# A change to a kernel

A Trainium2 kernel in raw Bass for eight cores. Each change is traced through the code before it is run; then its result is given, and at the end why.

## The inputs

From the reference program:

~~~python
kernel_name = 'mk_decoder_postln_d2_seqx_r8_5637a0'
~~~

The reference program's inputs, by name, type and shape, before any split over the cores:

~~~text
x: float32 [32, 64, 128]
ctx_1024: float32 [32, 64, 128]
mask_BxS2_bf1: bool [32, 64]
L0_attn_Wq: float32 [128, 128]
L0_attn_bq: float32 [128]
L0_attn_Wk: float32 [128, 128]
L0_attn_bk: float32 [128]
L0_attn_Wv: float32 [128, 128]
L0_attn_bv: float32 [128]
L0_xattn_Wq: float32 [128, 128]
L0_xattn_bq: float32 [128]
L0_xattn_Wk: float32 [128, 128]
L0_xattn_bk: float32 [128]
L0_xattn_Wv: float32 [128, 128]
L0_xattn_bv: float32 [128]
L0_xattn_Wo: float32 [128, 128]
L0_xattn_bo: float32 [128]
L0_ffn_Wq: float32 [128, 128]
L0_ffn_bq: float32 [128]
L0_ffn_Wk: float32 [128, 128]
L0_ffn_bk: float32 [128]
L0_ffn_Wv: float32 [128, 128]
L0_ffn_bv: float32 [128]
L0_ffn_Wo: float32 [128, 128]
L0_ffn_bo: float32 [128]
L0_ffn_Wg: float32 [128, 8]
L0_ffn_bg: float32 [8]
L0_ffn_W1: float32 [8, 128, 512]
L0_ffn_b1: float32 [8, 512]
L0_ffn_W2: float32 [8, 512, 128]
L0_ffn_b2: float32 [8, 128]
L1_attn_w_qkv: float32 [128, 384]
L1_attn_b_qkv: float32 [384]
L1_attn_w_out: float32 [128, 128]
L1_attn_b_out: float32 [128]
L1_xattn_Wq: float32 [128, 128]
L1_xattn_bq: float32 [128]
L1_xattn_Wk: float32 [128, 128]
L1_xattn_bk: float32 [128]
L1_xattn_Wv: float32 [128, 128]
L1_xattn_bv: float32 [128]
L1_xattn_Wo: float32 [128, 128]
L1_xattn_bo: float32 [128]
L1_xattn_g0: float32 [128]
L1_xattn_b0: float32 [128]
L1_xattn_g1: float32 [128]
L1_xattn_b1: float32 [128]
L1_ffn_router_w: float32 [8, 128]
L1_ffn_w_gate: float32 [8, 256, 128]
L1_ffn_w_up: float32 [8, 256, 128]
L1_ffn_w_down: float32 [8, 128, 256]
~~~

## The kernel

This version passes the check below. Parts that the changes do not touch are left out, as marked.

~~~python
from contextlib import ExitStack
import concourse.bass as bass
from concourse import mybir
F32 = mybir.dt.float32
F16 = mybir.dt.float16
BF16 = mybir.dt.bfloat16
U8 = mybir.dt.uint8
ALU = mybir.AluOpType
ACT = mybir.ActivationFunctionType
AX = mybir.AxisListType.X
P = 128
D = 128
SEQ = 64
BATCH = 32
CORES = 8
CORE_SEQS = BATCH // CORES
TOKENS = CORE_SEQS * SEQ
TILES = TOKENS // P
PAIR = P // SEQ
HEADS = 16
HD = D // HEADS
GROUPS = 4
GH = HEADS // GROUPS
HALF = HEADS // 2 * SEQ
VW = HD + 1
E = 8
D0 = 512 // P
F1 = 256 // P
INNER = (D0, F1)
BANK = 512
RING = 4
HIDDEN = 6
Y_RING = (2, 4)
BIASES, BIASED = 8, 3
LAG = 4
EPS = 1e-5
MHA_SCALE = float(HD) ** -0.5
ONE_SCALE = float(D) ** -0.5
ROPE_SCALE = 0.125
MASKED = -1e8
ATT = [["0q", "0k", "0v", "row 0v"],
# ... lines 42 to 45 left out
def att_width(name):
    return E if "gate" in name else D
W_OF = {}
W_PARTS = [0]
for part in ATT:
    at = W_PARTS[-1]
# ... lines 52 to 55 left out
W_ATT = W_PARTS[-1]
# ... lines 57 to 61 left out
W_MIX = W_DN1 + E * F1 * D
LOAD, PART = 2048, 512
COLS = ["0q", "0k", "0q partner", "0k partner", "m0k", "m2k", "m0q", "m1q", "m2q", "1q", "1k", "m1k", "m0v", "m1v"]
C_OF = {name: n for n, name in enumerate(COLS)}
C_B1 = len(COLS)
N_COLS = C_B1 + E * D0
K_ID, K_ROPE, K_BLOCK = 0, P, P + SEQ
K_SIGN = K_BLOCK + GH
K_IOTA = K_SIGN + 1
K_ROPE_Q = K_IOTA + E
N_CONST = K_ROPE_Q + SEQ
H_X, H_CONST = 0, TOKENS
H_COLS = H_CONST + N_CONST
N_HEAD = H_COLS + N_COLS
CLOCK = {"start": (5, 0), "x0T": (1, 1), "v0": (2, 2), "o0": (1, 1), "v2ctx": (3, 3), "xT": (1, 1), "m0.o": (0, 0),
         "m1.o": (0, 0), "m2.o": (0, 8), "oT": (2, 0), "m2.oT": (2, 2), "m0.w": (1, 5), "m1.w": (1, 5), "v1": (4, 1), "o1": (1, 1), "w1": (1, 1),
         "zT": (1, 1), "m2.w": (0, 4), "x6T": (1, 1), "y": (6, 4), "s": (0, 3)}
NORMS = [(0, "lb.var"), (0, "lb.a"), (1, "lb.stats"), (1, "lb.var"), (1, "lb.a"), (0, "lb"), (1, "lb"), (0, "l4.var"), (0, "l4.ve"), (1, "l4.ve")]
NORM_CLOCK = 2
class Signal:
    def __init__(self, sem, steps, inc=1):
        self.sem, self.steps, self.inc, self.given = sem, list(steps), inc, 0
        self.value = {x: (n + 1) * inc for n, x in enumerate(self.steps)}
        assert len(self.value) == len(self.steps)
    def after(self, step):
        return self.sem, self.value[step]
    def done(self, step):
        assert self.steps[self.given] == step, (self.steps[self.given], step)
        self.given += 1
        return self.sem, self.inc
def in_quarters(i, hb):
    return i == 1 and hb == 1
def by_head(i, hb):
    return i == 0 and hb == 0
def tensor_steps(i):
    first = ["x0T", "qk0", "v0", "ctxT", "s0", "kctx", "pT0", "o0", "v2ctx"]
    heads = {m: [f"m{m}.xT", f"m{m}.q"] + ["m1.k", "m1.v"] * (m == 1) + ["m2.qt"] * (m == 2) + [f"m{m}.sA", f"m{m}.s", f"m{m}.pT0"]
             + [f"m{m}.pT1a"] * in_quarters(i, 1) + [f"m{m}.pT1", f"m{m}.o", f"m{m}.oT", f"m{m}.w"] for m in range(3)}
    second = ["x2T", "qk1", "v1", "s1", "pT1", "o1", "w1", "zT", "g0", "gT", "gb"]
    return first + heads[0] + second + heads[1] + heads[2] + ["x6T", "g1"]
def scalar_steps(i):
    first = ["x0T", "ctxT", "p0", "k2", "pT0"]
    heads = {m: [f"m{m}.xT", f"m{m}.q"] + ["m1.v"] * (m == 1) + [f"m{m}.p0"] + [f"m{m}.p1a"] * in_quarters(i, 1) + [f"m{m}.p1", f"m{m}.pt0"]
             + [f"m{m}.pt1b"] * in_quarters(i, 1) + [f"m{m}.oT"] for m in range(3)}
    norm = {n: [f"{n}.ln", f"{n}.rstd"] for n in ("l0", "l1", "l2", "l3")}
    second = ["x2T", "q1", "p1", "pT1", "o1", "zT", "z16", "g0", "gT"]
    return (first + norm["l0"] + heads[0] + norm["l1"] + second + norm["l2"] + heads[1] + norm["l3"] + heads[2]
            + ["gelu", "x16", "x6T"])
def vector_steps(i):
    def norm(n, pool=False, affine=False):
        return [f"{n}.stats", f"{n}.var"] + [f"{n}.ve"] * pool + [f"{n}.a"] * affine + [n]
    first = ["q0", "k0", "v0", "nm0", "k0ctx", "vctx", "rec0", "y0"]
    heads = {m: ["m1.kbd"] * (m == 1) + ["m2.qt"] * (m == 2) + [f"m{m}.mx0"] + [f"m{m}.sc0"] * (not by_head(i, 0)) + [f"m{m}.mx1"]
             + ([f"m{m}.sc1a", f"m{m}.sc1", f"m{m}.pt1a"] if in_quarters(i, 1) else [f"m{m}.sc1", f"m{m}.pt1"])
             + [f"m{m}.den", f"m{m}.o"] + ["m2.oq"] * (m == 2) for m in range(3)}
    second = ["k1", "v1", "xb", "nm1", "rec1", "z", "z16", "gnm", "grec", "gates0", "yx", "yb"]
    return (first + norm("l0") + ["v2ctx"] + heads[0] + norm("l1") + second + norm("l2") + heads[1] + norm("l3")
            + heads[2] + norm("la", True, True) + ["m2.shift", "m2.y"] + norm("lb", True, True) + norm("l4", True)
            + ["x16"] + norm("l5", True))
def pool_steps():
    return ["k0", "k2", "la", "lb", "l4", "l5"]
def build(nc, t):
    ctx = ExitStack()
    with ctx:
        def sb(name, shape, dt=F32):
            return ctx.enter_context(nc.sbuf_tensor(name, shape, dt))
        def sem(name):
            return ctx.enter_context(nc.semaphore(name))
# ... lines 130 to 136 left out
        first_row16 = sb("first_row16", [P, SEQ], BF16)
# ... lines 138 to 145 left out
        amask = sb("amask", [P, TILES, P], BF16)
# ... lines 147 to 149 left out
        xT = sb("xT", [P, TILES, P])
# ... lines 151 to 153 left out
        qT = sb("qT", [P, TILES, P])
        kT = sb("kT", [P, TILES, P])
        kbd = [sb(f"kbd{m}", [P, TILES, GH, P]) for m in range(3)]
        vpad = [sb(f"vpad{m}", [P, TILES, PAIR, HEADS // 2, 2, VW]) for m in range(3)]
        v1 = sb("v1", [SEQ, TILES, PAIR, D])
        probs = sb("probs", [P, TILES, 2, HALF])
# ... lines 160 to 164 left out
        qt = sb("qt", [P, TILES, D])
        mx = sb("mx", [P, TILES, 2, HEADS // 2])
        rden = sb("rden", [P, TILES, HEADS])
        sm = sb("sm", [P, TILES, 4])
        stats = sb("stats", [P, TILES, 6])
        mv = sb("mv", [P, TILES, 2])
        ve = sb("ve", [P, TILES, 1])
        rstd = sb("rstd", [P, TILES, 1])
        ge = sb("ge", [P, TILES, E])
        gates = sb("gates", [P, 2, TILES, E])
        gatesT = sb("gatesT", [E, TILES, P])
        gw = sb("gw", [P, 12, TILES, E])
        gm = sb("gm", [P, 8, TILES])
        x16 = sb("x16", [P, 2, 2, TOKENS], F16)
        h32 = sb("h32", [P, HIDDEN, TOKENS])
        h16 = sb("h16", [P, HIDDEN, 2, TOKENS], F16)
        banks = {x: [ctx.enter_context(nc.psum_tensor(f"bank_{x}{i}", [P, BANK], F32)) for i in range(TILES)] for x in "abcx"}
        head_in, ctx_in = sem("head_in"), sem("ctx_in")
        watt_in = [sem(f"watt_in{n}") for n in range(len(W_PARTS) - 1)]
        mask_in, b2_in, stored = sem("mask_in"), sem("b2_in"), sem("stored")
        loads = [0, 2, 1, 3] + list(range(W_GA1 // LOAD, W_MIX // LOAD))
        hi_loads = [n for n in loads if n < W_DN1 // LOAD]
        parts = ([x for e in range(E) for x in (W_UP0 // PART + e, W_DN0 // PART + e)]
                 + [x for c in range((W_UP1 - W_GA1) // PART) for x in (W_GA1 // PART + c, W_UP1 // PART + c)])
        wmix32_in = [sem(f"wmix32_in{n}") for n in loads]
        wmix_hi_in = {n: sem(f"wmix_hi_in{n}") for n in hi_loads}
        filled, rotated, masked, idle_filled = sem("filled"), sem("rotated"), sem("masked"), sem("idle_filled")
        wmix_lo = Signal(sem("wmix_lo"), parts)
        pe_did = [Signal(sem(f"tensor_did{i}"), tensor_steps(i)) for i in range(TILES)]
        act_did = [Signal(sem(f"scalar_did{i}"), scalar_steps(i)) for i in range(TILES)]
        dve_did = [Signal(sem(f"vector_did{i}"), vector_steps(i)) for i in range(TILES)]
        pool_did = [Signal(sem(f"pool_did{i}"), pool_steps()) for i in range(TILES)]
# ... lines 197 to 212 left out
        def h32_after(c):
            return (h32_by_vector if c in h32_by_vector.value else h32_by_scalar).after(c)
        def column(f, n):
            return n if f else n // D0 * D0 + (0, 2, 1, 3)[n % D0]
        def used_after(c):
            f, n = c
            return h_used.after(c) if c in h_used.value else y_full.after((f, n // INNER[f]))
        def lockstep(chain):
            live = [chain(i) for i in range(TILES)]
            while live:
                live = [c for c in live if next(c, "ended") != "ended"]
# ... lines 224 to 226 left out
        def weight(name):
            return watt[:, W_OF[name]:W_OF[name] + att_width(name)]
        def parity(ap, u):
            return ap.rearrange("p (j u i) -> p u j i", u=2, i=HD)[:, u]
        def row(name):
            return weight("row " + name)
        def col(name):
            return cols[:, C_OF[name]:C_OF[name] + 1]
        def at_bank(x, i, a=0, n=P):
            return banks[x][i][:, a:a + n]
        def scores(i, hb):
            return banks["ab"[hb]][i][:].rearrange("p (h k) -> p h k", k=SEQ)
        def attended(i):
            return at_bank("b", i, 0, HEADS * VW).rearrange("p (h w) -> p h w", h=HEADS)
        def up_bank(n):
            return banks["ab"[n % 2]][n % RING // 2]
        def y_bank(f, e):
            n = e % Y_RING[f]
            return banks["x"][n][:, 0:TOKENS] if n < 2 else banks["c"][n - 2][:, TOKENS:2 * TOKENS]
        def by_seq(ap):
            return ap.rearrange("p (s k) -> p s k", s=PAIR)
        def blocks(ap):
            return ap.unsqueeze(1).broadcast_to([P, GH, P])
        block_mask = kc[:, K_BLOCK:K_BLOCK + GH].unsqueeze(2).broadcast_to([P, GH, P])
        @block.sync
        def _(sp):
            sp.dma_start(head[:], t["head"]).then_inc(head_in, 16)
            sp.dma_start(cs[:].rearrange("p t d -> p (t d)"), t["ctx"]).then_inc(ctx_in, 16)
            at = slice(W_PARTS[1], W_PARTS[2])
            sp.dma_start(watt[:, at], t["watt"][:, at]).then_inc(watt_in[1], 16)
# ... lines 257 to 266 left out
        def _(pe):
            mm = nc.tensor.matmul
            def transpose(out, src, n=P):
                return nc.tensor.transpose(out, src, kc[0:n, K_ID:K_ID + n])
            def prod3(out, left, right, first=True, last=True, check=False):
                mm(out, left(0), right(0), start=first, stop=False, skip_group_check=check)
                mm(out, left(0), right(1), start=False, stop=False, skip_group_check=check)
                return mm(out, left(1), right(0), start=False, stop=last, skip_group_check=check)
            def keep_clock(step, i, x="a"):
                for _ in range(CLOCK[step][i]):
                    mm(banks[x][i][:], idle[:, 0:P], idle[:], start=True, stop=True)
            def project(out, name, src):
                return mm(out, weight(name), src, start=True, stop=True)
            def with_bias(out, name):
                mm(out, first_row[:], row(name), start=True, stop=False)
            def project_tokens(out, src, name):
                return mm(out, src, weight(name), start=True, stop=True)
            def values_of(out, name, src):
                for b in range(PAIR):
                    for u in range(2):
                        last = mm(out[64 * u:64 * u + 64, b * 64:(b + 1) * 64], src[:, b * SEQ:(b + 1) * SEQ], parity(weight(name), u),
                                  start=True, stop=True)
                return last
            def single(i, a):
                pe.wait_ge(*act_did[i].after("x2T" if a else "x0T"))
                if a == 0:
                    pe.wait_ge(rotated, 1)
# ... lines 294 to 323 left out
                for b in range(PAIR):
                    at = slice(b * SEQ, (b + 1) * SEQ)
                    if a:
                        last = mm(at_bank("x", i)[:, at], v1[:, i, b], p1T[:, i, at], start=True, stop=True)
                    else:
                        last = mm(at_bank("x", i)[at], p1T[:, i, at], v1[:, i, b], start=True, stop=True)
                last.then_inc(*pe_did[i].done(f"o{a}"))
                keep_clock(f"o{a}", i)
                yield
                if a == 0:
                    pe.wait_ge(*act_did[i].after("k2"))
                    values_of(at_bank("c", i, 2 * P), "m2v", k2T[:, i]).then_inc(*pe_did[i].done("v2ctx"))
                    keep_clock("v2ctx", i)
                else:
                    pe.wait_ge(*act_did[i].after("o1"))
                    project_tokens(at_bank("c", i), oT[:, i], "1o").then_inc(*pe_did[i].done("w1"))
                    keep_clock("w1", i)
                yield
            def mha(i, m, normed):
                pe.wait_ge(*dve_did[i].after(normed))
                transpose(at_bank("x", i), xs[:, i]).then_inc(*pe_did[i].done(f"m{m}.xT"))
                keep_clock("xT", i)
                yield
                pe.wait_ge(*act_did[i].after(f"m{m}.xT"))
                project(at_bank("x", i, P), f"m{m}q", xT[:, i]).then_inc(*pe_did[i].done(f"m{m}.q"))
                if m == 1:
                    project(at_bank("c", i), "m1k", xT[:, i]).then_inc(*pe_did[i].done("m1.k"))
                if m == 2:
                    mm(at_bank("c", i), xT[:, i], weight("m2q"), start=True, stop=True).then_inc(*pe_did[i].done("m2.qt"))
                if m == 0:
                    pe.wait_ge(masked, 4)
                    pe.wait_ge(*dve_did[i].after("vctx"))
                    for hb in range(2):
                        for b in range(PAIR):
                            at = slice(b * SEQ, (b + 1) * SEQ)
                            mm(banks["ab"[hb]][i][at, :], first_row16[:], amask[:, i, at].unsqueeze(1).broadcast_to([P, HEADS // 2, SEQ]),
                               start=True, stop=False, skip_group_check=True)
                yield
                def score(groups, step):
                    for g in groups:
                        rows = slice(32 * g, 32 * g + 32)
                        for b in range(PAIR):
                            at = slice(b * SEQ, (b + 1) * SEQ)
                            last = mm(at_bank("ab"[g // 2], i, g % 2 * 256, 256)[at], qT[rows, i, at], kbd[m][rows, i, :, at],
                                      start=m > 0, stop=m > 0 or g % 2 == 1, skip_group_check=m == 0)
                    last.then_inc(*pe_did[i].done(f"m{m}.{step}"))
                pe.wait_ge(*act_did[i].after(f"m{m}.q"))
                if m == 1:
                    values_of(at_bank("x", i, 3 * P), "m1v", xT[:, i]).then_inc(*pe_did[i].done("m1.v"))
                pe.wait_ge(*(dve_did[i].after("m1.kbd") if m == 1 else pool_did[i].after(f"k{m}")))
                score((0, 2), "sA")
                pe.wait_ge(*pe_did[i].after(f"m{m}.sA"))
                score((1, 3), "s")
                if i:
                    for j in range(TILES):
                        if m == 1:
                            pe.wait_ge(*act_did[j].after("m1.v"))
                        with_bias(at_bank("x", j, 2 * P), f"m{m}o")
                        if m < 2:
                            mm(at_bank("x", j, 2 * P), xT[:, j], kc[:, K_ID:K_ID + P], start=False, stop=False)
                    if m != 1:
                        pe.wait_ge(*dve_did[i].after("m2.qt" if m else "v2ctx"))
                    keep_clock("s", i, "c")
                yield
                def transposed(hb):
                    pe.wait_ge(*act_did[i].after(f"m{m}.p{hb}a" if in_quarters(i, hb) else f"m{m}.p{hb}"))
                    for j in range(4):
                        if in_quarters(i, hb) and j == 2:
                            pe.wait_ge(*act_did[i].after(f"m{m}.p1"))
                        last = transpose(at_bank("c", 0, j * P) if in_quarters(i, hb) and j > 1 else at_bank("ca"[hb], i, j * P),
                                         probs[:, i, hb, j * P:(j + 1) * P])
                        if in_quarters(i, hb) and j == 1:
                            last.then_inc(*pe_did[i].done(f"m{m}.pT1a"))
                    last.then_inc(*pe_did[i].done(f"m{m}.pT{hb}"))
                def attend(hb):
                    if hb == 0:
                        pe.wait_ge(*act_did[i].after(f"m{m}.pt0"))
                    else:
                        pe.wait_ge(*dve_did[i].after(f"m{m}.pt1a" if in_quarters(i, hb) else f"m{m}.pt1"))
                    for j in range(4):
                        if in_quarters(i, hb) and j == 2:
                            pe.wait_ge(*act_did[i].after(f"m{m}.pt1b"))
                        for b in range(PAIR):
                            last = mm(at_bank("b", i, (4 * hb + j) * 2 * VW, 2 * VW)[64 * b:64 * b + 64], pt[:, i, hb, j * P + b * SEQ:j * P + (b + 1) * SEQ],
                                      vpad[m][:, i, b, 4 * hb + j].rearrange("p u w -> p (u w)"), start=True, stop=True)
                    if hb == 1:
                        last.then_inc(*pe_did[i].done(f"m{m}.o"))
                        keep_clock(f"m{m}.o", i)
                transposed(0)
                transposed(1)
                if i == 0:
                    attend(0)
                yield
                if i:
                    attend(0)
                attend(1)
                yield
                pe.wait_ge(*dve_did[i].after("la" if m == 2 else f"m{m}.o"))
                transpose(at_bank("c", i), zs[:, i] if m == 2 else os_[:, i].rearrange("p h d -> p (h d)")).then_inc(*pe_did[i].done(f"m{m}.oT"))
                keep_clock("m2.oT" if m == 2 else "oT", i)
                if m < 2:
                    yield
                pe.wait_ge(*act_did[i].after(f"m{m}.oT"))
                mm(at_bank("x", i, 2 * P), oT[:, i], weight(f"m{m}o"), start=False, stop=True).then_inc(*pe_did[i].done(f"m{m}.w"))
                keep_clock(f"m{m}.w", i)
                yield
            def before_mixture0(i):
# ... lines 431 to 433 left out
                pe.wait_ge(head_in, 16)
                transpose(at_bank("x", i), xs[:, i]).then_inc(*pe_did[i].done("x0T"))
                keep_clock("x0T", i)
                pe.wait_ge(watt_in[0], 16)
                yield
                yield from single(i, 0)
                pe.wait_ge(filled, 3)
                pe.wait_ge(watt_in[2], 16)
                yield from mha(i, 0, "l0")
# ... lines 443 to 452 left out
                with_bias(at_bank("c", i, P, E), "gate")
                mm(at_bank("c", i, P, E), xT[:, i], weight("gate 0"), start=False, stop=True).then_inc(*pe_did[i].done("g0"))
                yield
            def gate_biases(i):
                pe.wait_ge(*dve_did[i].after("gates0"))
                transpose(at_bank("c", i, 3 * P)[0:E], gates[:, 0, i]).then_inc(*pe_did[i].done("gT"))
                yield
            def add_gate_biases(i):
                pe.wait_ge(*act_did[i].after("gT"))
                pe.wait_ge(b2_in, 16)
                mm(at_bank("c", i), gatesT[:, i], b2[:], start=True, stop=True).then_inc(*pe_did[i].done("gb"))
                yield
            def before_mixture1(i):
# ... lines 466 to 468 left out
                if i == 0:
                    for j, step in NORMS:
                        pe.wait_ge(*dve_did[j].after(step))
                        for _ in range(NORM_CLOCK):
                            mm(banks["a"][0][:], idle[:, 0:P], idle[:], start=True, stop=True)
# ... lines 474 to 477 left out
            def gate_scores(i):
                pe.wait_ge(*act_did[i].after("x6T"))
                mm(at_bank("c", i, P, E), xT[:, i], weight("gate 1"), start=True, stop=True).then_inc(*pe_did[i].done("g1"))
                yield
            def mixture(f):
# ... lines 483 to 535 left out
        def _(act):
            go = nc.scalar.activation
            def copied(i, step, dst, src):
                act.wait_ge(*pe_did[i].after(step))
                go(dst, src, ACT.Copy).then_inc(*act_did[i].done(step))
            def norm(i, name):
                act.wait_ge(*dve_did[i].after(f"{name}.var"))
                go(ve[:, i], mv[:, i, 1:2], ACT.Ln, bias=eps[:]).then_inc(*act_did[i].done(f"{name}.ln"))
                act.wait_ge(*act_did[i].after(f"{name}.ln"))
                go(rstd[:, i], ve[:, i], ACT.Exp, scale=-0.5).then_inc(*act_did[i].done(f"{name}.rstd"))
                yield
            def softmax(i, a):
                act.wait_ge(*dve_did[i].after(f"nm{a}"))
                go(p1[:, i], at_bank("x", i, 3 * P, SEQ), ACT.Exp, bias=sm[:, i, 1:2],
                   accum_out=sm[:, i, 2:3]).then_inc(*act_did[i].done(f"p{a}"))
                yield
                if a == 0:
                    act.wait_ge(*pe_did[i].after("kctx"))
                    go(k2T[:, i], at_bank("c", i, P), ACT.Identity, bias=col("m2k")).then_inc(*act_did[i].done("k2"))
                copied(i, f"pT{a}", p1T[:, i], at_bank("a", i, 2 * P)[0:SEQ])
                yield
            def mha(i, m):
                copied(i, f"m{m}.xT", xT[:, i], at_bank("x", i))
                yield
                act.wait_ge(*pe_did[i].after(f"m{m}.q"))
                act.wait_ge(rotated, 3)
                go(qT[:, i], at_bank("x", i, P), ACT.Identity, bias=qcol[:, m:m + 1], scale=MHA_SCALE).then_inc(*act_did[i].done(f"m{m}.q"))
                yield
                if m == 1:
                    act.wait_ge(*pe_did[i].after("m1.v"))
                    for u in range(2):
                        at = slice(64 * u, 64 * u + 64)
                        last = go(vpad[1][at, i, :, :, u, 0:HD], at_bank("x", i, 3 * P)[at].rearrange("p (b j d) -> p b j d", b=PAIR, d=HD), ACT.Copy)
                    last.then_inc(*act_did[i].done("m1.v"))
                    yield
                def exp(hb):
                    if by_head(i, hb):
                        act.wait_ge(*dve_did[i].after(f"m{m}.mx{hb}"))
                        for h in range(HEADS // 2):
                            last = go(probs[:, i, hb, h * SEQ:(h + 1) * SEQ], scores(i, hb)[:, h], ACT.Exp, bias=mx[:, i, hb, h:h + 1])
                    elif in_quarters(i, hb):
                        act.wait_ge(*dve_did[i].after(f"m{m}.sc{hb}a"))
                        go(probs[:, i, hb, 0:256], probs[:, i, hb, 0:256], ACT.Exp).then_inc(*act_did[i].done(f"m{m}.p{hb}a"))
                        act.wait_ge(*dve_did[i].after(f"m{m}.sc{hb}"))
                        last = go(probs[:, i, hb, 256:512], probs[:, i, hb, 256:512], ACT.Exp)
                    else:
                        act.wait_ge(*dve_did[i].after(f"m{m}.sc{hb}"))
                        last = go(probs[:, i, hb], probs[:, i, hb], ACT.Exp)
                    last.then_inc(*act_did[i].done(f"m{m}.p{hb}"))
                exp(0)
                exp(1)
                act.wait_ge(*pe_did[i].after(f"m{m}.pT0"))
                go(pt[:, i, 0], banks["c"][i][:], ACT.Copy).then_inc(*act_did[i].done(f"m{m}.pt0"))
                if in_quarters(i, 1):
                    act.wait_ge(*pe_did[i].after(f"m{m}.pT1"))
                    go(pt[:, i, 1, 256:512], banks["c"][0][:, 256:512], ACT.Copy).then_inc(*act_did[i].done(f"m{m}.pt1b"))
                if m == 2 and i == TILES - 1:
                    nc.scalar.preload_act_table_set("gelu_and_others")
                yield
                if m < 2:
                    act.wait_ge(*pe_did[i].after(f"m{m}.oT"))
                    go(oT[:, i], at_bank("c", i), ACT.Identity, bias=col(f"m{m}v")).then_inc(*act_did[i].done(f"m{m}.oT"))
                    yield
                else:
                    copied(i, f"m{m}.oT", oT[:, i], at_bank("c", i))
            def before_mixture0(i):
# ... lines 602 to 605 left out
                yield from softmax(i, 0)
                act.wait_ge(filled, 3)
                yield from norm(i, "l0")
                yield from mha(i, 0)
# ... lines 610 to 613 left out
                act.wait_ge(rotated, 3)
                go(qT[:, i], at_bank("x", i, P), ACT.Identity, bias=col("1q"), scale=ONE_SCALE).then_inc(*act_did[i].done("q1"))
                yield
                yield from softmax(i, 1)
                copied(i, "o1", oT[:, i], at_bank("x", i))
                yield
                copied(i, "zT", xT[:, i], at_bank("x", i))
                go(x16[:, 0, 0, i * P:(i + 1) * P], at_bank("x", i), ACT.Copy).then_inc(*act_did[i].done("z16"))
                yield
                act.wait_ge(*dve_did[i].after("gnm"))
                go(ge[:, i], at_bank("c", i, P, E), ACT.Exp, bias=sm[:, i, 1:2], accum_out=sm[:, i, 2:3]).then_inc(*act_did[i].done("g0"))
                yield
            def gate_biases(i):
                copied(i, "gT", gatesT[:, i], at_bank("c", i, 3 * P)[0:E])
                yield
            def before_mixture1(i):
# ... lines 630 to 632 left out
                yield from mha(i, 2)
                act.wait_ge(*pe_did[i].after("m2.w"))
                go(ys[:, i], at_bank("x", i, 2 * P), ACT.Gelu).then_inc(*act_did[i].done("gelu"))
                if i == TILES - 1:
                    nc.scalar.preload_act_table_set("silu_and_others")
                yield
                act.wait_ge(*pe_did[i].after("x6T"))
                go(x16[:, 1, 0, i * P:(i + 1) * P], at_bank("x", i), ACT.Copy).then_inc(*act_did[i].done("x16"))
                yield
                act.wait_ge(*dve_did[i].after("x16"))
                copied(i, "x6T", xT[:, i], at_bank("x", i))
                yield
            def mixture0():
                for n in range(E * D0):
# ... lines 647 to 651 left out
                    if c in hi_done.value:
                        go(h16[:, n % HIDDEN, 0], up_bank(n)[:, 0:TOKENS], ACT.Relu, bias=bias).then_inc(*hi_done.done(c))
                    else:
                        go(h32[:, n % HIDDEN], up_bank(n)[:, 0:TOKENS], ACT.Relu, bias=bias).then_inc(*h32_by_scalar.done(c))
                    if n == BIASES:
                        lockstep(gate_biases)
            def mixture1():
                for n in range(E * F1):
                    c = (1, n)
                    act.wait_ge(*up_full.after(c))
                    if n >= HIDDEN:
                        act.wait_ge(*used_after((1, n - HIDDEN)))
                    go(h32[:, n % HIDDEN], up_bank(n)[:, 0:TOKENS], ACT.Silu).then_inc(*silu_done.done(c))
                    if n == 4:
                        act.wait_ge(*gate_link.after(12))
                        go(gw[:, 2:4], gw[:, 0:2], ACT.Tanh, scale=0.5).then_inc(gate_tanh, 1)
            def weights(n):
                at = slice(W_PARTS[n], W_PARTS[n + 1])
                act.dma_start(watt[:, at], t["watt"][:, at]).then_inc(watt_in[n], 16)
# ... lines 671 to 681 left out
        def _(dve):
            v = nc.vector
            tt, stt = v.tensor_tensor, v.scalar_tensor_tensor
            def norm_stats(i, name, src):
                v.bn_stats(stats[:, i], src).then_inc(*dve_did[i].done(f"{name}.stats"))
                dve.wait_ge(*dve_did[i].after(f"{name}.stats"))
                v.bn_aggr(mv[:, i], stats[:, i]).then_inc(*dve_did[i].done(f"{name}.var"))
            def norm(i, name, src, pool=False, gain=None, shift=None, dst=None):
                dst = xs[:, i] if dst is None else dst
                norm_stats(i, name, src)
# ... lines 692 to 697 left out
                yield
                dve.wait_ge(*(pool_did[i].after(name) if pool else act_did[i].after(f"{name}.rstd")))
                if gain is None:
                    last = v.tensor_scalar(dst, src, mv[:, i, 0:1], rstd[:, i], ALU.subtract, ALU.mult)
# ... lines 702 to 705 left out
                yield
            def place_values(i, m, src, step):
                for u in range(2):
                    at = slice(64 * u, 64 * u + 64)
                    last = v.tensor_copy(vpad[m][at, i, :, :, u, 0:HD], src[at].rearrange("p (b j d) -> p b j d", b=PAIR, d=HD))
                last.then_inc(*dve_did[i].done(step))
            def single(i, a):
                dve.wait_ge(*pe_did[i].after(f"qk{a}"))
# ... lines 714 to 725 left out
                dve.wait_ge(*pe_did[i].after(f"s{a}"))
                v.reduce_max(sm[:, i, 1:2], at_bank("x", i, 3 * P, SEQ), AX, negate=True).then_inc(*dve_did[i].done(f"nm{a}"))
                yield
                if a == 0:
# ... lines 730 to 736 left out
            def mask():
                seqs = (lambda ap: ap.rearrange("p t (s k) -> p (t s) k", s=PAIR))
                dve.wait_ge(mask_in, 16)
                v.tensor_copy(kmask[:].rearrange("p t k -> p (t k)"), kmask8[:]).then_inc(masked, 1)
                dve.wait_ge(masked, 1)
                v.reduce_max(seq_any[:], seqs(kmask[:]), AX).then_inc(masked, 1)
                dve.wait_ge(masked, 2)
                tt(seqs(ctx_low[:]), seqs(kmask[:]), seq_any[:].unsqueeze(2).broadcast_to([P, TILES * PAIR, SEQ]), ALU.subtract).then_inc(masked, 1)
                dve.wait_ge(masked, 3)
                v.tensor_scalar(amask[:], ctx_low[:], -MASKED, None, ALU.mult).then_inc(masked, 1)
            def context(i):
                dve.wait_ge(masked, 4)
                dve.wait_ge(*pe_did[i].after("kctx"))
                stt(k0T[:, i], at_bank("b", i, P), col("m0k"), kmask[:, i], ALU.add, ALU.mult).then_inc(*dve_did[i].done("k0ctx"))
                dve.wait_ge(filled, 3)
                place_values(i, 0, at_bank("b", i, 2 * P), "vctx")
                yield
            def mha(i, m):
                if m == 1:
                    dve.wait_ge(*pe_did[i].after("m1.k"))
                    stt(kbd[1][:, i], blocks(at_bank("c", i)), col("m1k"), block_mask, ALU.add, ALU.mult).then_inc(*dve_did[i].done("m1.kbd"))
                if m == 2:
                    dve.wait_ge(*pe_did[i].after("m2.qt"))
                    dve.wait_ge(rotated, 4)
                    tt(qt[:, i], at_bank("c", i), row("m2q"), ALU.add).then_inc(*dve_did[i].done("m2.qt"))
                yield
                def shifted(hb, h0, h1):
                    at = slice(h0, h1)
                    return tt(probs[:, i, hb].rearrange("p (h k) -> p h k", k=SEQ)[:, at], scores(i, hb)[:, at],
                              mx[:, i, hb, at].unsqueeze(2).broadcast_to([P, h1 - h0, SEQ]), ALU.add)
                dve.wait_ge(*pe_did[i].after(f"m{m}.s"))
                for hb in range(2):
                    v.reduce_max(mx[:, i, hb], scores(i, hb), AX, negate=True).then_inc(*dve_did[i].done(f"m{m}.mx{hb}"))
                    if by_head(i, hb):
                        continue
                    dve.wait_ge(*dve_did[i].after(f"m{m}.mx{hb}"))
                    if in_quarters(i, hb):
                        shifted(hb, 0, 4).then_inc(*dve_did[i].done(f"m{m}.sc{hb}a"))
                        shifted(hb, 4, 8).then_inc(*dve_did[i].done(f"m{m}.sc{hb}"))
                    else:
                        shifted(hb, 0, 8).then_inc(*dve_did[i].done(f"m{m}.sc{hb}"))
                yield
                if in_quarters(i, 1):
                    dve.wait_ge(*pe_did[i].after(f"m{m}.pT1a"))
                    v.tensor_copy(pt[:, i, 1, 0:256], at_bank("a", i, 0, 256)).then_inc(*dve_did[i].done(f"m{m}.pt1a"))
                else:
                    dve.wait_ge(*pe_did[i].after(f"m{m}.pT1"))
                    v.tensor_copy(pt[:, i, 1], banks["a"][i][:]).then_inc(*dve_did[i].done(f"m{m}.pt1"))
                yield
                if m == 2 and i:
                    yield
                dve.wait_ge(*pe_did[i].after(f"m{m}.o"))
                v.reciprocal(rden[:, i], attended(i)[:, :, HD]).then_inc(*dve_did[i].done(f"m{m}.den"))
                dve.wait_ge(*dve_did[i].after(f"m{m}.den"))
                tt(os_[:, i], attended(i)[:, :, 0:HD], rden[:, i].unsqueeze(2).broadcast_to([P, HEADS, HD]), ALU.mult).then_inc(*dve_did[i].done(f"m{m}.o"))
                yield
            def residual(i, m, name):
                dve.wait_ge(*pe_did[i].after(f"m{m}.w"))
                yield from norm(i, name, at_bank("x", i, 2 * P))
            def before_mixture0(i):
                yield from single(i, 0)
                dve.wait_ge(*pe_did[i].after("o0"))
                stt(at_bank("x", i, 2 * P), at_bank("x", i), sm[:, i, 3:4], xs[:, i], ALU.mult, ALU.add).then_inc(*dve_did[i].done("y0"))
                dve.wait_ge(*dve_did[i].after("y0"))
                yield from norm(i, "l0", at_bank("x", i, 2 * P))
                dve.wait_ge(*pe_did[i].after("v2ctx"))
                place_values(i, 2, at_bank("c", i, 2 * P), "v2ctx")
                yield from mha(i, 0)
# ... lines 805 to 814 left out
                dve.wait_ge(*pe_did[i].after("g0"))
                v.reduce_max(sm[:, i, 1:2], at_bank("c", i, P, E), AX, negate=True).then_inc(*dve_did[i].done("gnm"))
                yield
            def gates0(i):
                dve.wait_ge(*act_did[i].after("g0"))
                v.reciprocal(sm[:, i, 3:4], sm[:, i, 2:3]).then_inc(*dve_did[i].done("grec"))
                dve.wait_ge(*dve_did[i].after("grec"))
                v.tensor_scalar(gates[:, 0, i], ge[:, i], sm[:, i, 3:4], None, ALU.mult).then_inc(*dve_did[i].done("gates0"))
                yield
            def residuals(i):
                tt(ys[:, i], zs[:, i], xs[:, i], ALU.add).then_inc(*dve_did[i].done("yx"))
                yield
            def add_biases(i):
                dve.wait_ge(*pe_did[i].after("gb"))
                dve.wait_ge(*y_read.after((0, BIASED - 1)))
                tt(ys[:, i], ys[:, i], at_bank("c", i), ALU.add).then_inc(*dve_did[i].done("yb"))
                yield
# ... lines 832 to 849 left out
            def mixture0():
                inner = D0
                for n in range(E * D0 + LAG):
# ... lines 853 to 855 left out
                    if c in h32_by_vector.value:
                        bias = cols[:, C_B1 + column(0, n):C_B1 + column(0, n) + 1]
                        dve.wait_ge(*hi_done.after(c))
                        if n >= HIDDEN:
                            dve.wait_ge(*used_after((0, n - HIDDEN)))
                        v.tensor_scalar(h32[:, n % HIDDEN], up_bank(n)[:, 0:TOKENS], bias, 0.0, ALU.add, ALU.max).then_inc(*h32_by_vector.done(c))
                    if n >= LAG and (n - LAG) % inner == inner - 1:
                        weigh(0, (n - LAG) // inner)
                        if (n - LAG) // inner == BIASED - 1:
                            lockstep(add_biases)
            def gates1():
# ... lines 867 to 870 left out
                def spread(ap):
                    return ap.unsqueeze(2).broadcast_to([P, TILES, E])
                def first_of(vals, top, c, onehot, n):
                    tt(onehot, vals, spread(top), ALU.is_equal).then_inc(*gate_link.done(n))
                    dve.wait_ge(*gate_link.after(n))
                    stt(tmp, onehot, -float(E), iota, ALU.mult, ALU.add).then_inc(*gate_link.done(n + 1))
                    dve.wait_ge(*gate_link.after(n + 1))
                    yield
                    v.tensor_reduce(c, tmp, AX, ALU.min).then_inc(*gate_link.done(n + 2))
                    dve.wait_ge(*gate_link.after(n + 2))
                    tt(onehot, tmp, spread(c), ALU.is_equal).then_inc(*gate_link.done(n + 3))
                    dve.wait_ge(*gate_link.after(n + 3))
                    yield
# ... lines 884 to 888 left out
                v.reduce_max(m1, lg, AX)
                stt(ab, lg, -1.0, lg, ALU.mult, ALU.max).then_inc(*gate_link.done(1))
                dve.wait_ge(*gate_link.after(1))
                yield
                yield from first_of(lg, m1, c1, one1, 2)
                tt(t1, lg, spread(m1), ALU.subtract)
                stt(masked, one1, -1e30, lg, ALU.mult, ALU.add).then_inc(*gate_link.done(6))
                dve.wait_ge(*gate_link.after(6))
                v.reduce_max(m2, masked, AX)
                tt(k1, ab, spread(m1), ALU.max).then_inc(*gate_link.done(7))
                dve.wait_ge(*gate_link.after(7))
                yield
                yield from first_of(masked, m2, c2, one2, 8)
                tt(t2, masked, spread(m2), ALU.subtract)
                tt(k2, ab, spread(m2), ALU.max).then_inc(*gate_link.done(12))
                dve.wait_ge(*gate_link.after(12))
                stt(k1, k1, -0.02, t1, ALU.mult, ALU.is_le)
# ... lines 906 to 919 left out
                yield
                v.reduce_sum(gm[:, 4:6], kept, AX).then_inc(*gate_link.done(17))
                dve.wait_ge(*gate_link.after(17))
                yield
# ... lines 924 to 945 left out
            def before_mixture1(i):
# ... lines 947 to 954 left out
                flat = os_[:, i].rearrange("p h d -> p (h d)")
                dve.wait_ge(*dve_did[i].after("m2.o"))
                tt(flat, flat, qt[:, i], ALU.add).then_inc(*dve_did[i].done("m2.oq"))
                dve.wait_ge(*dve_did[i].after("m2.oq"))
                yield from norm(i, "la", flat, pool=True, gain=row("g0"), shift=row("b0"), dst=zs[:, i])
                if i == 0:
                    yield
                tt(cs[:, i], xs[:, i], row("b1"), ALU.add).then_inc(*dve_did[i].done("m2.shift"))
                dve.wait_ge(*act_did[i].after("gelu"))
                tt(ys[:, i], ys[:, i], zs[:, i], ALU.add).then_inc(*dve_did[i].done("m2.y"))
                dve.wait_ge(*dve_did[i].after("m2.y"))
                yield from norm(i, "lb", ys[:, i], pool=True, gain=row("g1"), shift=cs[:, i], dst=ys[:, i])
                dve.wait_ge(*dve_did[i].after("lb"))
# ... lines 968 to 972 left out
            def leave(i):
                dve.wait_ge(*y_read.after((1, E - 1)))
                yield from norm(i, "l5", ys[:, i], pool=True)
# ... lines 976 to 993 left out
        def _(pool):
            g = nc.gpsimd
            def split(n):
                down = W_DN0 // PART <= n < W_GA1 // PART
                at = slice(n * PART, n * PART + (PART // 2 if down else PART))
                pool.wait_ge(wmix32_in[n * PART // LOAD], 16)
                pool.wait_ge(wmix_hi_in[n * PART // LOAD], 16)
                g.tensor_tensor(wmix[:, 1, at], wmix32[:, at], wmix[:, 0, at], ALU.subtract).then_inc(*wmix_lo.done(n))
            def key_blocks(i, m):
                pool.wait_ge(*(act_did[i].after("k2") if m else dve_did[i].after("k0ctx")))
                g.tensor_tensor(kbd[m][:, i], blocks((k2T if m else k0T)[:, i]), block_mask, ALU.mult).then_inc(*pool_did[i].done(f"k{m}"))
            def power(i, name):
                pool.wait_ge(*dve_did[i].after(f"{name}.ve"))
                g.tensor_tensor(rstd[:, i], ve[:, i], half[:], ALU.pow).then_inc(*pool_did[i].done(name))
            def lo(f, n):
                c = (f, n)
                pool.wait_ge(*hi_done.after(c))
                pool.wait_ge(*h32_after(c))
                g.tensor_tensor(h16[:, n % HIDDEN, 1], h32[:, n % HIDDEN], h16[:, n % HIDDEN, 0], ALU.subtract).then_inc(*lo_done.done(c))
            def load_hi(n):
                into, of = (x[:, n * LOAD:(n + 1) * LOAD].rearrange("p (e k) -> p e k", k=PART) for x in (wmix[:, 0], t["wmix"]))
                half_of = PART // 2 if W_DN0 // LOAD <= n < W_GA1 // LOAD else PART
                pool.dma_start(into[:, :, 0:half_of], of[:, :, 0:half_of]).then_inc(wmix_hi_in[n], 16)
# ... lines 1017 to 1064 left out
    bias = {"0q": f["L0_attn_bq"], "0k": f["L0_attn_bk"], "0v": f["L0_attn_bv"],
            "m1q": bqkv[0:D], "m1k": bqkv[D:2 * D], "m1v": bqkv[2 * D:], "m1o": f["L1_attn_b_out"]}
# ... lines 1067 to 1071 left out
        bias[x] = f[f"L1_xattn_{x}"]
# ... lines 1073 to 1076 left out
    def att(name):
        return np.broadcast_to(bias[name[4:]][None], (P, att_width(name))) if name.startswith("row ") else proj[name]
# ... lines 1079 to 1101 left out
    def by_tile(a):
        return a.reshape(TILES, P, D).transpose(1, 0, 2).reshape(P, TOKENS)
# ... lines 1104 to 1109 left out
def kernel(**inputs):
    import numpy as np
    import concourse.bacc as bacc
    from concourse.bass_utils import run_bass_kernel_spmd
    nc = bacc.Bacc("TRN2", target_bir_lowering=False, num_devices=CORES)
    cores = [{"in_" + name: np.ascontiguousarray(a) for name, a in core.items()} for core in _arrays(inputs)]
    t = {name[3:]: nc.dram_tensor(name, a.shape, mybir.dt.from_np(a.dtype), kind="ExternalInput").ap() for name, a in cores[0].items()}
    t["out"] = nc.dram_tensor("out", (TOKENS, D), F32, kind="ExternalOutput").ap()
    build(nc, t)
    r = run_bass_kernel_spmd(nc, cores, core_ids=list(range(CORES)))
    return np.concatenate([core["out"].reshape(CORE_SEQS, SEQ, D) for core in r.results], axis=0)
~~~

## The check

Each version is built for the chip and then run in the instruction-level simulator with its race detector on. The run must end, and the outputs must be finite and agree with the reference within bounds. A version can fail by a data race, a semaphore race, a deadlock, NaN or inf, wrong values, a read of memory that it has not written, or a refusal by the build. The simulator fills memory that was never written with NaN and refuses most reads of bytes that still belong to an earlier tile. The race detector takes semaphore waits and drains, with what follows from them, as order. Queue order serves between TensorE's matmuls and transposes, except in the row-tile case below; on another engine it does not order a compute instruction's write after an earlier compute instruction's read, whatever the distance. It also counts as data races, when nothing orders them, two engines on one PSUM bank and 32-partition quadrant, reads included; two matmuls from different row tiles of one tiling mode into one bank and quadrant; and two Pool instructions in which different Q7 cores both read or both write the same 16 partitions, the cores being counted from each operand's start partition. A wait on an engine's compute instruction covers its earlier compute instructions. Most reads of SBUF or PSUM bytes last written under another tensor's name are refused, padding included.

## Change 1, to the kernel above

~~~diff
--- before.py
+++ after.py
@@ -73,7 +73,7 @@
 H_X, H_CONST = 0, TOKENS
 H_COLS = H_CONST + N_CONST
 N_HEAD = H_COLS + N_COLS
-CLOCK = {"start": (5, 0), "x0T": (1, 1), "v0": (2, 2), "o0": (1, 1), "v2ctx": (3, 3), "xT": (1, 1), "m0.o": (0, 0),
+CLOCK = {"start": (5, 0), "x0T": (1, 1), "v0": (2, 2), "o0": (1, 1), "xT": (1, 1), "m0.o": (0, 0),
          "m1.o": (0, 0), "m2.o": (0, 8), "oT": (2, 0), "m2.oT": (2, 2), "m0.w": (1, 5), "m1.w": (1, 5), "v1": (4, 1), "o1": (1, 1), "w1": (1, 1),
          "zT": (1, 1), "m2.w": (0, 4), "x6T": (1, 1), "y": (6, 4), "s": (0, 3)}
 NORMS = [(0, "lb.var"), (0, "lb.a"), (1, "lb.stats"), (1, "lb.var"), (1, "lb.a"), (0, "lb"), (1, "lb"), (0, "l4.var"), (0, "l4.ve"), (1, "l4.ve")]
@@ -95,7 +95,7 @@
     return i == 0 and hb == 0
 def tensor_steps(i):
     first = ["x0T", "qk0", "v0", "ctxT", "s0", "kctx", "pT0", "o0", "v2ctx"]
-    heads = {m: [f"m{m}.xT", f"m{m}.q"] + ["m1.k", "m1.v"] * (m == 1) + ["m2.qt"] * (m == 2) + [f"m{m}.sA", f"m{m}.s", f"m{m}.pT0"]
+    heads = {m: [f"m{m}.xT", f"m{m}.q"] + ["m1.k", "m1.v"] * (m == 1) + ["m2.qt"] * (m == 2) + [f"m{m}.sA"] + [f"m{m}.sB"] * by_head(i, 0) + [f"m{m}.s", f"m{m}.pT0"]
              + [f"m{m}.pT1a"] * in_quarters(i, 1) + [f"m{m}.pT1", f"m{m}.o", f"m{m}.oT", f"m{m}.w"] for m in range(3)}
     second = ["x2T", "qk1", "v1", "s1", "pT1", "o1", "w1", "zT", "g0", "gT", "gb"]
     return first + heads[0] + second + heads[1] + heads[2] + ["x6T", "g1"]
@@ -178,7 +178,9 @@
         x16 = sb("x16", [P, 2, 2, TOKENS], F16)
         h32 = sb("h32", [P, HIDDEN, TOKENS])
         h16 = sb("h16", [P, HIDDEN, 2, TOKENS], F16)
-        banks = {x: [ctx.enter_context(nc.psum_tensor(f"bank_{x}{i}", [P, BANK], F32)) for i in range(TILES)] for x in "abcx"}
+        pair = ctx.enter_context(nc.psum_tensor("bank_ac0", [P, 2, BANK], F32))
+        banks = {x: [pair[:, "ac".index(x)] if x in "ac" and i == 0 else ctx.enter_context(nc.psum_tensor(f"bank_{x}{i}", [P, BANK], F32))[:]
+                     for i in range(TILES)] for x in "abcx"}
         head_in, ctx_in = sem("head_in"), sem("ctx_in")
         watt_in = [sem(f"watt_in{n}") for n in range(len(W_PARTS) - 1)]
         mask_in, b2_in, stored = sem("mask_in"), sem("b2_in"), sem("stored")
@@ -236,6 +238,8 @@
             return banks[x][i][:, a:a + n]
         def scores(i, hb):
             return banks["ab"[hb]][i][:].rearrange("p (h k) -> p h k", k=SEQ)
+        def first_scores():
+            return pair[:, :, 0:HALF // 2].rearrange("p two (h k) -> p two h k", k=SEQ)
         def attended(i):
             return at_bank("b", i, 0, HEADS * VW).rearrange("p (h w) -> p h w", h=HEADS)
         def up_bank(n):
@@ -333,16 +337,26 @@
                 if a == 0:
                     pe.wait_ge(*act_did[i].after("k2"))
                     values_of(at_bank("c", i, 2 * P), "m2v", k2T[:, i]).then_inc(*pe_did[i].done("v2ctx"))
-                    keep_clock("v2ctx", i)
+                    pe.wait_ge(filled, 3)
+                    pe.wait_ge(masked, 4)
+                    pe.wait_ge(*dve_did[i].after("vctx"))
+                    for x in "ab":
+                        open_scores(i, x, 4 if by_head(i, 0) and x == "a" else 8)
                 else:
                     pe.wait_ge(*act_did[i].after("o1"))
                     project_tokens(at_bank("c", i), oT[:, i], "1o").then_inc(*pe_did[i].done("w1"))
                     keep_clock("w1", i)
                 yield
+            def open_scores(i, x, heads):
+                for b in range(PAIR):
+                    at = slice(b * SEQ, (b + 1) * SEQ)
+                    mm(at_bank(x, i, 0, heads * SEQ)[at], first_row16[:], amask[:, i, at].unsqueeze(1).broadcast_to([P, heads, SEQ]),
+                       start=True, stop=False, skip_group_check=True)
             def mha(i, m, normed):
                 pe.wait_ge(*dve_did[i].after(normed))
                 transpose(at_bank("x", i), xs[:, i]).then_inc(*pe_did[i].done(f"m{m}.xT"))
-                keep_clock("xT", i)
+                if m:
+                    keep_clock("xT", i)
                 yield
                 pe.wait_ge(*act_did[i].after(f"m{m}.xT"))
                 project(at_bank("x", i, P), f"m{m}q", xT[:, i]).then_inc(*pe_did[i].done(f"m{m}.q"))
@@ -350,31 +364,39 @@
                     project(at_bank("c", i), "m1k", xT[:, i]).then_inc(*pe_did[i].done("m1.k"))
                 if m == 2:
                     mm(at_bank("c", i), xT[:, i], weight("m2q"), start=True, stop=True).then_inc(*pe_did[i].done("m2.qt"))
-                if m == 0:
-                    pe.wait_ge(masked, 4)
-                    pe.wait_ge(*dve_did[i].after("vctx"))
-                    for hb in range(2):
-                        for b in range(PAIR):
-                            at = slice(b * SEQ, (b + 1) * SEQ)
-                            mm(banks["ab"[hb]][i][at, :], first_row16[:], amask[:, i, at].unsqueeze(1).broadcast_to([P, HEADS // 2, SEQ]),
-                               start=True, stop=False, skip_group_check=True)
-                yield
-                def score(groups, step):
-                    for g in groups:
-                        rows = slice(32 * g, 32 * g + 32)
-                        for b in range(PAIR):
-                            at = slice(b * SEQ, (b + 1) * SEQ)
-                            last = mm(at_bank("ab"[g // 2], i, g % 2 * 256, 256)[at], qT[rows, i, at], kbd[m][rows, i, :, at],
-                                      start=m > 0, stop=m > 0 or g % 2 == 1, skip_group_check=m == 0)
-                    last.then_inc(*pe_did[i].done(f"m{m}.{step}"))
+                yield
+                def score(g, x, at_col):
+                    rows = slice(32 * g, 32 * g + 32)
+                    for b in range(PAIR):
+                        at = slice(b * SEQ, (b + 1) * SEQ)
+                        last = mm(at_bank(x, i, at_col, 256)[at], qT[rows, i, at], kbd[m][rows, i, :, at],
+                                  start=m > 0, stop=m > 0 or at_col > 0 or (by_head(i, 0) and g < 2), skip_group_check=m == 0)
+                    return last
                 pe.wait_ge(*act_did[i].after(f"m{m}.q"))
-                if m == 1:
-                    values_of(at_bank("x", i, 3 * P), "m1v", xT[:, i]).then_inc(*pe_did[i].done("m1.v"))
-                pe.wait_ge(*(dve_did[i].after("m1.kbd") if m == 1 else pool_did[i].after(f"k{m}")))
-                score((0, 2), "sA")
-                pe.wait_ge(*pe_did[i].after(f"m{m}.sA"))
-                score((1, 3), "s")
-                if i:
+                if by_head(i, 0):
+                    if m == 1:
+                        values_of(at_bank("x", i, 3 * P), "m1v", xT[:, i]).then_inc(*pe_did[i].done("m1.v"))
+                    if m == 0:
+                        pe.wait_ge(*dve_did[i].after("v2ctx"))
+                        open_scores(i, "c", 4)
+                    if m == 2:
+                        pe.wait_ge(*dve_did[i].after("m2.qt"))
+                    pe.wait_ge(*(dve_did[i].after("m1.kbd") if m == 1 else pool_did[i].after(f"k{m}")))
+                    score(0, "a", 0)
+                    score(1, "c", 0).then_inc(*pe_did[i].done(f"m{m}.sA"))
+                    score(2, "b", 0).then_inc(*pe_did[i].done(f"m{m}.sB"))
+                    if m == 1:
+                        pe.wait_ge(*act_did[1].after("m1.q"))
+                        values_of(at_bank("x", 1, 3 * P), "m1v", xT[:, 1]).then_inc(*pe_did[1].done("m1.v"))
+                    pe.wait_ge(*pe_did[i].after(f"m{m}.sB"))
+                    score(3, "b", 256).then_inc(*pe_did[i].done(f"m{m}.s"))
+                else:
+                    pe.wait_ge(*(dve_did[i].after("m1.kbd") if m == 1 else pool_did[i].after(f"k{m}")))
+                    score(0, "a", 0)
+                    score(2, "b", 0).then_inc(*pe_did[i].done(f"m{m}.sA"))
+                    pe.wait_ge(*pe_did[i].after(f"m{m}.sA"))
+                    score(1, "a", 256)
+                    score(3, "b", 256).then_inc(*pe_did[i].done(f"m{m}.s"))
                     for j in range(TILES):
                         if m == 1:
                             pe.wait_ge(*act_did[j].after("m1.v"))
@@ -410,9 +432,13 @@
                         last.then_inc(*pe_did[i].done(f"m{m}.o"))
                         keep_clock(f"m{m}.o", i)
                 transposed(0)
-                transposed(1)
                 if i == 0:
+                    transposed(1)
+                    yield
                     attend(0)
+                else:
+                    yield
+                    transposed(1)
                 yield
                 if i:
                     attend(0)
@@ -572,7 +598,7 @@
                     if by_head(i, hb):
                         act.wait_ge(*dve_did[i].after(f"m{m}.mx{hb}"))
                         for h in range(HEADS // 2):
-                            last = go(probs[:, i, hb, h * SEQ:(h + 1) * SEQ], scores(i, hb)[:, h], ACT.Exp, bias=mx[:, i, hb, h:h + 1])
+                            last = go(probs[:, i, hb, h * SEQ:(h + 1) * SEQ], first_scores()[:, h // 4, h % 4], ACT.Exp, bias=mx[:, i, hb, h:h + 1])
                     elif in_quarters(i, hb):
                         act.wait_ge(*dve_did[i].after(f"m{m}.sc{hb}a"))
                         go(probs[:, i, hb, 0:256], probs[:, i, hb, 0:256], ACT.Exp).then_inc(*act_did[i].done(f"m{m}.p{hb}a"))
@@ -583,7 +609,11 @@
                         last = go(probs[:, i, hb], probs[:, i, hb], ACT.Exp)
                     last.then_inc(*act_did[i].done(f"m{m}.p{hb}"))
                 exp(0)
-                exp(1)
+                if i == 0:
+                    exp(1)
+                yield
+                if i:
+                    exp(1)
                 act.wait_ge(*pe_did[i].after(f"m{m}.pT0"))
                 go(pt[:, i, 0], banks["c"][i][:], ACT.Copy).then_inc(*act_did[i].done(f"m{m}.pt0"))
                 if in_quarters(i, 1):
@@ -764,11 +794,14 @@
                     at = slice(h0, h1)
                     return tt(probs[:, i, hb].rearrange("p (h k) -> p h k", k=SEQ)[:, at], scores(i, hb)[:, at],
                               mx[:, i, hb, at].unsqueeze(2).broadcast_to([P, h1 - h0, SEQ]), ALU.add)
-                dve.wait_ge(*pe_did[i].after(f"m{m}.s"))
                 for hb in range(2):
+                    if by_head(i, hb):
+                        dve.wait_ge(*pe_did[i].after(f"m{m}.sA"))
+                        v.reduce_max(mx[:, i, hb].rearrange("p (two h) -> p two h", two=2), first_scores(), AX,
+                                     negate=True).then_inc(*dve_did[i].done(f"m{m}.mx{hb}"))
+                        continue
+                    dve.wait_ge(*pe_did[i].after(f"m{m}.s"))
                     v.reduce_max(mx[:, i, hb], scores(i, hb), AX, negate=True).then_inc(*dve_did[i].done(f"m{m}.mx{hb}"))
-                    if by_head(i, hb):
-                        continue
                     dve.wait_ge(*dve_did[i].after(f"m{m}.mx{hb}"))
                     if in_quarters(i, hb):
                         shifted(hb, 0, 4).then_inc(*dve_did[i].done(f"m{m}.sc{hb}a"))
~~~

### Trace

1. Hunks in order.
- `CLOCK` loses "v2ctx".
- `tensor_steps` gains `m{m}.sB` for tile 0.
- `banks` holds APs; a0 and c0 become the halves of `pair`, [P, 2, 512] F32.
- `first_scores()` views columns 0:256 of a0 and c0 as [P, 2, 4, 64].
- `single` with a == 0 loses its clock and gains waits on `filled`, `masked` and `vctx`, then `open_scores` on banks a and b.
- `mha` on PE: no "xT" clock at m = 0; the old mask block goes; tile 0 scores go to a0, c0, b0, b0; tile 1's m1.v matmuls move into tile 0's turn.
- `transposed(1)` and `attend(0)` are re-staged with one more yield.
- ACT: tile 0's exps read `first_scores()`; tile 1's `exp(1)` moves one stage later.
- DVE: tile 0's first max waits sA and reads `first_scores()`.

2. Space. PSUM was eight tensors of 512 × 4 = 2048 bytes. It is now one of 4096 and six of 2048, 16 KiB, all eight banks. Each matmul output stays in one 2 KiB half: `pair[:, 0]` or `pair[:, 1]`, columns 0:256 or fewer, or 128-wide pieces. The printed users slice with `[:]`, `[:, a:a+n]` or `[at]`, which an AP takes.

3. `Signal.done` order. Tile 0 lists q, (k, v), (qt), sA, sB, s, pT0, pT1, o. The code signals v first, sA after `score(1, "c", 0)`, sB after score 2, s after score 3. Tile 1 lists q, k, v, sA, s, pT0, pT1a, pT1. Its v is signalled in tile 0's turn, after tile 1's q and k in the previous lockstep stage and before its own sA. On ACT, tile 1 gives p0, p1a, p1, pt0, pt1b across the new yield. The asserts hold.

4. Can anything clobber the mask opened early? `keep_clock` defaults to bank "a" with start=True over 512 columns. After `open_scores(i, x, ...)` the next clock on that tile would have been "v2ctx" (removed) or "xT" (`if m:` now guards it). "o0" precedes the open, and the "s" clock names bank c1 after tile 1's scores. The m0 transposes and projections write bank x. The mask survives to the scores.

5. Readers of a and b before the early open. Bank b is read by `context` on DVE: `k0ctx`, then `place_values` ending in `vctx`; `dve_did[i].after("vctx")` covers both. Bank a's 2P piece is read by ACT's pT0 copy. The wait before o0 is in left-out lines (`single` is partly left out), but p1T is the o0 operand, and the old "o0" clock already overwrote bank a at this point. `masked` 4 covers amask; `filled` 3 moves earlier with its user `first_row16`.

6. Do those earlier waits cycle? vctx needs kctx, masked and filled. PE has issued kctx and o0 of both tiles before the first v2ctx stage. DVE's step list puts k0ctx and vctx before y0, so DVE does not wait for o0 first. Nothing printed for these signals depends on a later PE instruction.

7. Bank c0 at m = 0. `pe.wait_ge(*dve_did[i].after("v2ctx"))` precedes `open_scores(i, "c", 4)`, so the v2 values at 2P have been read; ACT's k2 read was waited on earlier. Both row halves get start=True on their own quadrants, setting the bits of columns 0:256. `score(1, "c", 0)` then has start=False and adds. By the Trainium skill's PSUM page, accumulation follows those bits, so a0 and c0 each hold mask plus score. Bank b opens all 512 columns and takes groups 2 and 3 without start.

8. Bank c0 at m = 1 and 2. m1.k and m2.qt both sit in c0 columns 0:128. The m1 score waits `m1.kbd`; the m2 score waits `m2.qt`, a new line for tile 0. Both DVE readers are closed before start=True overwrites.

9. Row tiles. K is 32 rows at 32g. a0 receives only group 0, c0 only group 1. b0 receives group 2, then `pe.wait_ge(*pe_did[i].after(f"m{m}.sB"))`, then group 3. The wait that used to be on sA has moved to the pair that still shares a bank. Tile 1 keeps 0 and 2, wait sA, 1 and 3. The masks use all 128 rows, another tiling mode, and are followed by scores in queue order.

10. DVE beside PE. mx0 waits sA, the last write to c0; PE order puts group 0 before it. While DVE reads a0 and c0, PE writes b0, x1, a1, b1 and x0, and with clock "s" c1. None is a0 or c0. mx1 waits `s` before reading b0. Shapes: input [P, 2, 4, 64], output [P, 2, 4] of mx; X reduces 64. One tensor input comes from PSUM, and the skill's advanced page allows one instruction to read several banks. Head h reads half h // 4, place h % 4: heads 0..3 are group 0 in a0, heads 4..7 group 1 in c0. Head 7 is `[:, 1, 3]`, columns 192:256 of c0, paired with bias mx 7.

11. Overwrite of c0 after the exps. `transposed(0)` of tile 0 waits `p0`, after all eight exps; those waited mx0, so both readers are done. `transposed(1)` into a0 waits `p1`, later on ACT.

12. Tile 1 also uses c0: j = 2, 3 of `transposed(1)`. Could it overwrite tile 0's pT0 result before ACT copies it? ACT's order is stage A: p0[0], p1[0], p0[1]; stage B: pt0[0], then p1a[1], p1[1]. PE waits p1a[1] and p1[1], both after pt0[0]; a wait on an engine's compute instruction covers its earlier compute instructions. Later, tile 0's m.oT into c0 follows `attend(1)` of tile 1, which waited pt1b.

13. Deadlock of the new stages. PE A: pT0[0], pT1[0], pT0[1]. PE B: attend(0)[0] waits pt0[0], which needs pT0[0] and ACT's p0[1], fed by sc0[1] after s[1]; all are issued. Then transposed(1)[1] waits p1[1]. ACT's pt1b waits pT1[1], which needs nothing later on ACT. DVE pt1[0], then pt1a[1], follow. Attend(0)[0] writes b0 after pt0[0], hence after p1[0], which waited sc1[0]: b0's reads are over.

14. m1.v of tile 1: PE waits `act_did[1].after("m1.q")` before writing x1 at 3P, closing ACT's read of x1. ACT issues q[1] before v[0], so no cycle. `with_bias` still waits m1.v of each j.

15. Forecast. Every suspicion closes in printed lines. The riskiest new access is tile 0's group 1 scores in c0 beside the other c0 users; `v2ctx`, `m1.kbd`, `m2.qt`, p0 and the ACT order pt0[0] before p1[1] close it. The remaining doubt is in left-out users of `banks` and the builder's view of the two-bank reduce. A pass is expected.

Verdict before the run: it passes the check (chance of passing: 86 in 100).

### Result

The version passed the check. It also gave the right result on a Trainium2 chip.

## Why change 1 passed

A near version failed with a data race:

~~~text
PsumBankConflict: PSUM bank conflict (core 0): PE WRITE(bank_x1) and the earlier Activation READ(bank_x1) both use PSUM bank 7, partitions 0-31, and nothing orders them: the earlier instruction is Activation instruction #101 and engine PE is only synchronized with Activation instructions through #100.
Prior Instruction I-1447 : ACT Activation wait:S[rotated]>=3 out=[dt.float32@qT_set+128:[[256, 128], [1, 128]]] in=[dt.float32@bank_x1_set+128:[[512, 128], [1, 128]], dt.float32@qcol_set+1:[[3, 128], [1, 1]], 0.3535533905932738, 0] func=ActivationFunctionType.Identity  update:S[scalar_did1]++1
[cut]
~~~

From that version to this one:

~~~diff
--- before.py
+++ after.py
@@ -387,4 +387,5 @@
                     score(2, "b", 0).then_inc(*pe_did[i].done(f"m{m}.sB"))
                     if m == 1:
+                        pe.wait_ge(*act_did[1].after("m1.q"))
                         values_of(at_bank("x", 1, 3 * P), "m1v", xT[:, 1]).then_inc(*pe_did[1].done("m1.v"))
                     pe.wait_ge(*pe_did[i].after(f"m{m}.sB"))
~~~

The easiest place to break is the m1 value product of tile 1, which now runs inside tile 0's turn on TensorE. The wait at the head of that block, `pe.wait_ge(*act_did[i].after(f"m{m}.q"))`, has i = 0 there, so it does not cover ScalarE's query copy of tile 1, which comes after tile 0's. The product writes `at_bank("x", 1, 3 * P)`, while ScalarE's `go(qT[:, i], at_bank("x", i, P), ...)` for tile 1 reads columns of that same bank. The check counts two engines on one PSUM bank and quadrant as a race even at different columns; the skill's PSUM page asks for the same guard, by bank rather than by address.

The line that keeps it right is `pe.wait_ge(*act_did[1].after("m1.q"))`. The near version differs only by lacking it, and its message names the pair: a PE write on bank_x1 against Activation #101, with PE synchronized through #100. That read goes to qT, starts at offset 128 of bank_x1 and takes its bias from qcol+1, so it is the m = 1 query copy of tile 1.

In the kernel before the change, tile 1 made this product in its own turn, where the same head wait had i = 1. The new wait cannot close a cycle through m1.v: ScalarE issues tile 1's q before its m1.v copy of tile 0.

The trace in hindsight. Step 14 decided it: it asked for ScalarE's read of x1 and found the added wait. Step 15 ranked the c0 accesses as riskiest; the near run shows x1 as a place where one missing line fails.

Step 2 is false in "columns 0:256 or fewer, or 128-wide pieces": `mm(banks[x][i][:], idle[:, 0:P], idle[:], ...)` writes 512 columns of a0, still one 2 KiB bank.

Steps 3, 6, 12, 13 and 14 lean on the tiles being run in lockstep, whose call is left out, and step 5 on left-out lines of `single`. Step 15's "Every suspicion closes in printed lines" is therefore false as written. The pass settles the build's acceptance of the two-bank reduce and the left-out users of `banks` in the simulator; the separate chip run gave the right result.

To carry over. When an instruction for one tile is moved into another tile's turn, re-index the waits that stood before it: a wait on the host tile's semaphore does not order the moved write against another engine's read of the moved tile's PSUM bank if that engine issues the read after the awaited instruction, even at other columns.
